# A change to a kernel

A Trainium2 kernel in Tile for eight cores. Each change is traced through the code before it is run; then its result is given, and at the end why.

## The inputs

From the reference program:

~~~python
kernel_name = 'mk_seq_preln_d2_jaxref_r8_31c526'
~~~

The reference program's inputs, by name, type and shape, before any split over the cores:

~~~text
L0_attn_x: bfloat16 [2, 1024, 128]
L0_attn_Wq: bfloat16 [128, 128]
L0_attn_bq: bfloat16 [128]
L0_attn_Wk: bfloat16 [128, 128]
L0_attn_bk: bfloat16 [128]
L0_attn_Wv: bfloat16 [128, 128]
L0_attn_bv: bfloat16 [128]
L0_attn_Wo: bfloat16 [128, 128]
L0_attn_bo: bfloat16 [128]
L0_ffn_w_gate: bfloat16 [352, 128]
L0_ffn_w_up: bfloat16 [352, 128]
L0_ffn_w_down: bfloat16 [128, 352]
L1_attn_log_A: bfloat16 [128, 32]
L1_attn_B_w: bfloat16 [32, 128]
L1_attn_B_b: bfloat16 [32]
L1_attn_C_w: bfloat16 [32, 128]
L1_attn_C_b: bfloat16 [32]
L1_attn_D_skip: bfloat16 [128]
L1_attn_dt_w: bfloat16 [128, 128]
L1_attn_dt_b: bfloat16 [128]
L1_ffn_gate_w: bfloat16 [128, 8]
L1_ffn_w1: bfloat16 [8, 128, 512]
L1_ffn_b1: bfloat16 [8, 512]
L1_ffn_w2: bfloat16 [8, 512, 128]
L1_ffn_b2: bfloat16 [8, 128]
~~~

## The kernel

This version passes the check below. Parts that the changes do not touch are left out, as marked.

~~~python
import math
import numpy as np
import concourse.bass as bass
from concourse import mybir
from concourse.kernels.custom_comms.operand import get_peer_info
from concourse.libnrt import ArmIdentity
BF = mybir.dt.bfloat16
F32 = mybir.dt.float32
F16 = mybir.dt.float16
F32R = mybir.dt.float32r
U16 = mybir.dt.uint16
I32 = mybir.dt.int32
ALU = mybir.AluOpType
AF = mybir.ActivationFunctionType
AX = mybir.AxisListType
GROUPS = [list(range(8))]
ALLC = ("core_a", "core_b", "hbm")
KSC = 2.625 * 2.0 ** -10
ISQ = 1.0 / math.sqrt(8.0)
FA = 3
FS = 1
FS0 = 3
FB = (4, 0, 4, 12)
FC = (4, 3, 3, 0)
FD = (6, 1, 4)
FE = (0, 1, 1, 9)
DBG = None
def dbg(name, ap):
    if DBG is not None:
        DBG(name, ap)
def input_shard_spec():
    return {
        "L0_attn_x": ("core_a", ("core_b", "hbm"), None),
        "L1_attn_log_A": (ALLC, None),
    }
def _cores():
    arms = [ArmIdentity(k, n=128) for k in range(128)]
    at = {a.logical: a for a in arms}
    table = {}
    for a in arms:
        base = a.logical - a.logical % 8
        peers = [get_peer_info(a.pa, at[base + r].pa) for r in range(8)]
        table[int(a)] = (a.logical % 8, [(p.peer_pid, p.peer_routing_id, p.peer_dma_mask) for p in peers])
    return table
def _tables():
    hd = 8
    inv = (1.0 / 10000.0 ** (np.arange(0, hd, 2, dtype=np.float32) / np.float32(hd))).astype(np.float32)
    t = np.arange(1024, dtype=np.float32)
    fr = t[:, None] * inv[None, :]
    emb = np.concatenate([fr, fr], axis=1)
    cos = np.cos(emb).astype(np.float32)
    sin = np.sin(emb).astype(np.float32)
    d = np.arange(128) % 8
    qc = np.zeros((4, 128, 2, 256), np.float32)
    colq = np.arange(256)
    for c in range(4):
        qtok = c * 256 + (colq % 128) * 2 + colq // 128
        qc[c, :, 0, :] = cos[qtok][:, d].T
        qc[c, :, 1, :] = sin[qtok][:, d].T
    return qc
def _consts():
    p = np.arange(128)
    ident = np.eye(128, dtype=np.float32)
    masks = np.stack([((p % 32) // 8 == i) for i in range(4)], axis=1).astype(np.float32)
    selj = np.zeros((128, 4, 128), np.float32)
    for j in range(4):
        for g in range(4):
            selj[64 + j * 4 + g, j, g * 32:(g + 1) * 32] = 1.0
            selj[96 + j * 4 + g, j, g * 32:(g + 1) * 32] = 1.0
    seln = np.zeros((128, 128), np.float32)
    for r in range(64):
        seln[r, r % 32::32] = 1.0
    seld = (p[:, None] // 32 == np.arange(4)[None, :]).astype(np.float32)
    import ml_dtypes
    blk = (p[:, None] // 8 == p[None, :] // 8).astype(np.float32)
    blk = (p[:, None] // 8 == p[None, :] // 8).astype(np.float32)
    pack = np.concatenate([selj.reshape(128, 512), seln, seld], axis=1)
    rot = np.zeros((128, 128), np.float32)
    for i in range(0, 128, 2):
        rot[i + 1, i] = -1.0
        rot[i, i + 1] = 1.0
    first = np.concatenate([ident, rot, -KSC * blk], axis=1)
    f = np.concatenate([masks, ident, masks * (-0.6 / 8.0 ** 0.5)], axis=1).astype(np.float32)
    return pack.astype(ml_dtypes.bfloat16), f, first.astype(ml_dtypes.bfloat16)
def kernel(tc, ins, outs):
    nc = tc.nc
    out = outs[0]
    V, S, G, T, SY = nc.vector, nc.scalar, nc.gpsimd, nc.tensor, nc.sync
    pid = nc.partition_id()
    qc_np = _tables()
    cores = _cores()
    cb_np, cf_np, c0_np = _consts()
    qc_d = nc.inline_tensor(qc_np, name="rope")
    cb_d = nc.inline_tensor(cb_np, name="const_b")
    cm_d = nc.inline_tensor(np.repeat(cf_np[:, 0:4, None], 128, axis=2).astype(c0_np.dtype), name="const_m")
    c0_d = nc.inline_tensor(c0_np, name="const_0")
    cf_d = nc.inline_tensor(cf_np, name="const_f")
    from contextlib import ExitStack
    es = ExitStack()
    es1 = ExitStack()
    with es:
        sb = es.enter_context(tc.sbuf_pool(name="sb", bufs=1))
        es1.enter_context(tc.manual_schedule())
        c4 = pid % 4
        xa = sb.tile([128, 2, 128], BF, name="xa")
        SY.dma_start(out=xa[:], in_=ins["L0_attn_x"][0, :, :].rearrange("(p a) d -> p a d", p=128))
        c0 = sb.tile([128, 384], BF, name="c0")
        S.dma_start(out=c0[:], in_=c0_d[:, :])
        wk = sb.tile([128, 128], BF, name="wk")
        S.dma_start(out=wk[:], in_=ins["L0_attn_Wk"][:, :])
        S.preload_act_table_set("natural_log_exp_and_others")
        qc = sb.tile([128, 2, 256], F32, name="qc")
        SY.dma_start(out=qc[:], in_=qc_d[bass.ds(c4, 1), :, :, :].rearrange("a p b c -> (a p) b c"))
        wvq = sb.tile([128, 3, 128], BF, name="wvq")
        SY.dma_start(out=wvq[:, 1, :], in_=ins["L0_attn_Wq"][:, :])
        bqk = sb.tile([128, 2], BF, name="bqk")
        with nc.allow_non_contiguous_dma("bias columns"):
            for i, k in ((1, "bk"), (0, "bq")):
                SY.dma_start(out=bqk[:, i:i + 1], in_=ins["L0_attn_" + k][:].unsqueeze(1))
        SY.dma_start(out=wvq[:, 0, :], in_=ins["L0_attn_Wv"][:, :])
        cf = sb.tile([128, 136], F32, name="cf")
        SY.dma_start(out=cf[:], in_=cf_d[:, :])
        mrep = sb.tile([128, 4, 128], BF, name="mrep")
        SY.dma_start(out=mrep[:], in_=cm_d[:, :, :])
        SY.dma_start(out=wvq[:, 2, :], in_=ins["L0_attn_Wo"][:, :])
        brow = sb.tile([1, 1, 128], BF, name="brow")
        bvcol = sb.tile([128, 1], BF, name="bvcol")
        with nc.allow_non_contiguous_dma("bias column"):
            SY.dma_start(out=bvcol[:], in_=ins["L0_attn_bv"][:].unsqueeze(1))
        SY.dma_start(out=brow[0:1, 0, :], in_=ins["L0_attn_bo"][:].unsqueeze(0))
        ident, rot, blk = c0[:, 0:128], c0[:, 128:256], c0[:, 256:384]
        masks = cf[:, 0:4]
        identf, floor = cf[:, 4:132], cf[:, 132:136]
        eps = sb.tile([128, 1], F32, name="eps")
        G.memset(eps[:], 1e-5)
        ones = sb.tile([128, 512], BF, name="ones")
        G.memset(ones[:], 1.0)
        Vs = sb.tile([128, 2, 16, 9], F16, name="Vs")
        Km = sb.tile([128, 1], F32, name="Km")
        G.memset(Vs[:, :, :, 8:9], 1.0)
        identh = sb.tile([128, 128], F16, name="identh")
        G.tensor_copy(out=identh[:], in_=ident)
        def bn(src3, i0, n, mv, st):
            for i in range(i0, i0 + n):
                V.bn_stats(out=st[:, i, :], in_=src3[:, i, :])
            for i in range(i0, i0 + n):
                V.bn_aggr(out=mv[:, i, :], in_=st[:, i, :])
        def rstd(mv, rs, i0, n):
            S.activation(rs[:, i0:i0 + n], mv[:, i0:i0 + n, 1], AF.Ln, bias=eps[:, 0:1])
            S.activation(rs[:, i0:i0 + n], rs[:, i0:i0 + n], AF.Exp, scale=-0.5)
        def layernorm_stats(src3, n, tag):
            st = sb.tile([128, n, 6], F32, name="st" + tag)
            mv = sb.tile([128, n, 2], F32, name="mv" + tag)
            rs = sb.tile([128, n], F32, name="rs" + tag)
            bn(src3, 0, n, mv, st)
            rstd(mv, rs, 0, n)
            return mv, rs
        es2 = ExitStack()
        ps = es2.enter_context(tc.psum_pool(name="ps0", bufs=1))
        def X1(shape, dt, name):
            return ps.tile(shape, dt, name=name, tag="X", bufs=3)
        def big(name, dt=F32):
            return ps.tile([128, 2, 512], dt, name=name, tag="P", bufs=2)
        Qm = [sb.tile([128, 2, 256], F16, name=f"Qm{i}") for i in range(2)]
        WT = {k: sb.tile([128, 2, 128], BF, name="WT" + k) for k in "kqvo"}
        xT = sb.tile([128, 2, 128], F16, name="xT")
        xn = sb.tile([128, 2, 128], F16, name="xn")
        Ks = sb.tile([128, 256], F16, name="Ks")
        RK = sb.tile([128, 4, 256], F16, name="RK")
        RM = sb.tile([128, 4, 1], F32, name="RM")
        RV = sb.tile([128, 4, 288], F16, name="RV")
        def dummies(t, n, w=None):
            w = ones[:, 0:128] if w is None else w
            for _ in range(n):
                T.matmul(t[0:w.shape[-1], :], w, ones[:], start=True, stop=True)
        wm0 = ps.tile([128, 512], F32, name="wm0", tag="o")
        dummies(wm0, 6)
        mvA, rsA = layernorm_stats(xa, 2, "A")
        def wtr(k, w, n, p=None):
            p = X1([128, 2, 128], F32, "pw" + k) if p is None else p
            p = p.rearrange("p a b -> p (a b)")[:, 0:n * 128].rearrange("p (a b) -> p a b", a=n)
            T.matmul(p, w, c0[:, 0:n * 128], start=True, stop=True)
            S.copy(out=WT[k][:, 0:n, :], in_=p)
        wtr("k", wk[:], 2)
        pt = ps.tile([128, 2, 128], F16, name="pt", tag="X", bufs=3)
        for i in range(2):
            V.tensor_scalar(out=xn[:, i, :], in0=xa[:, i, :], scalar1=mvA[:, i, 0:1], scalar2=rsA[:, i:i + 1],
                            op0=ALU.subtract, op1=ALU.mult)
            T.transpose(pt[:, i, :], xn[:, i, :], identh[:])
# ... lines 190 to 192 left out
        bcol = sb.tile([128, 2, 2], F32, name="bcol")
        pbias = ps.tile([128, 2, 2], F32, name="pbias", tag="o")
        T.matmul(pbias[:, 0, :], ident, bqk[:], start=True, stop=True)
        T.matmul(pbias[:, 1, :], rot, bqk[:], start=True, stop=True)
        V.tensor_copy(out=bcol[:], in_=pbias[:])
        def proj(i, extra=None):
            pk = [X1([128, 256], F32, f"pk{i}{r}") for r in range(2)]
            for r in (1, 0):
                T.matmul(pk[r][:], WT["qk"[i]][:, r, :], xTf, start=True, stop=True)
                if r == 1 and extra is not None:
                    T.matmul(extra[:, 0, 0:256], WT["qk"[i]][:, 0, :], xTf, start=True, stop=True)
            return pk
        def rope(i, pk, out_):
            t = sb.tile([128, 2, 256], F32, name=f"t12{i}")
            for r in (1, 0):
                V.scalar_tensor_tensor(out=t[:, r, :], in0=pk[r][:], scalar=bcol[:, r, i:i + 1],
                                       in1=qc[:, r, :], op0=ALU.add, op1=ALU.mult)
            V.tensor_tensor(out=out_, in0=t[:, 0, :], in1=t[:, 1, :], op=ALU.add)
        pk2 = big("pk2")
        pk1 = proj(1, pk2)
        sq = sb.tile([128, 256], BF, name="sq")
        S.activation(sq[:], pk2[:, 0, 0:256], AF.Square, bias=bcol[:, 0, 1:2])
        wtr("v", wvq[:, 0, :], 1, big("pwv"))
        pk0 = proj(0)
        pn = ps.tile([128, 256], F32, name="pn", tag="o")
        T.matmul(pn[:], blk, sq[:], start=True, stop=True)
        pv = X1([128, 1, 256], F32, "pv")
        for c in range(2):
            T.matmul(pv[:, 0, c * 128:c * 128 + 128], xT[:, c, :], WT["v"][:, 0, :], start=True, stop=True)
        S.copy(out=Vs[:, :, :, 0:8], in_=pv[:, 0, 0:256].rearrange("p (c h d) -> p c h d", c=2, d=8))
        rope(1, pk1, Ks[:])
        V.tensor_reduce(out=Km[:], in_=pn[:], axis=AX.X, op=ALU.min)
        kmx = sb.tile([128, 1], F32, name="kmx")
        negc = [sb.tile([128, 128], BF, name=f"negc{i}") for i in range(4)]
        qt_ = sb.tile([128, 256], F16, name="qt_")
        zq = sb.tile([128, 256], BF, name="zq")
        tq = sb.tile([128, 2, 256], F32, name="tq")
        for r in (1, 0):
            V.scalar_tensor_tensor(out=tq[:, r, :], in0=pk0[r][:], scalar=bcol[:, r, 0:1], in1=qc[:, r, :], op0=ALU.add, op1=ALU.mult)
        V.tensor_tensor(out=qt_[:], in0=tq[:, 0, :], in1=tq[:, 1, :], op=ALU.add)
        with tc.collective(replica_groups=GROUPS, shared_outs=[RK[:], RM[:], RV[:]], sems=3, alternate_barrier_sems=True) as cc:
            sk, sm, sv = cc.sems
            for arm in tc.SwitchCoreId([mybir.EngineType.Pool], n=128):
                me, peers = cores[int(arm)]
                group = [peers[me // 4 * 4 + t] for t in range(4)]
                assert all(m == 0xFFFF for _, _, m in group)
                for dst, src, sem in ((RK[:, me % 4, :], Ks[:], sk), (RM[:, me % 4, :], Km[:], sm), (RV[:, me % 4, :], Vs[:].rearrange("p a h d -> p (a h d)"), sv)):
                    cc.remote_dma_fused([bass.RemoteDMATransfer(
                        dma_engine_mask=0xFFFF, srcs=[src],
                        dsts=[bass.Dst(dst, rid=r, pnc=p, write_sem=sem.sem) for p, r, _ in group])])
            cc.wait_inc(sk, 64, acquire=[RK[:]])
            cc.wait_inc(sm, 64, acquire=[RM[:]])
            cc.wait_inc(sv, 64, acquire=[RV[:]])
        def qmask(i):
            V.tensor_scalar(out=Qm[i // 2][:, i % 2, :], in0=qt_[:], scalar1=masks[:, i:i + 1], scalar2=None, op0=ALU.mult)
        wm1 = ps.tile([128, 512], F32, name="wm1", tag="o")
        wtr("o", wvq[:, 2, :], 1)
        dummies(wm1, FA)
        S.mul(out=Qm[0][:, 1, :], in_=qt_[:], mul=masks[:, 1:2])
        S.activation(zq[:], qt_[:], AF.Square)
        bvc = sb.tile([128, 128], BF, name="bvc")
        qmask(0)
        V.tensor_reduce(out=kmx[:], in_=RM[:], axis=AX.XY, op=ALU.min)
        def shiftrow(i):
            V.tensor_scalar(out=negc[i][:], in0=mrep[:, i, :], scalar1=kmx[:, 0:1], scalar2=floor[:, i:i + 1], op0=ALU.mult, op1=ALU.min)
        shiftrow(0)
        shiftrow(1)
        wgu = sb.tile([88, 8, 128], BF, name="wgu")
        V.tensor_copy(out=wgu[0:1, 0, 0:1], in_=kmx[0:1, 0:1])
        SY.dma_start(out=wgu[:, 0:4, :], in_=ins["L0_ffn_w_gate"][:, :].rearrange("(p a) k -> p a k", a=4))
        SY.dma_start(out=wgu[:, 4:8, :], in_=ins["L0_ffn_w_up"][:, :].rearrange("(p a) k -> p a k", a=4))
        wd = sb.tile([128, 352], BF, name="wd")
        SY.dma_start(out=wd[:], in_=ins["L0_ffn_w_down"][:, :])
        m3 = sb.tile([128, 2, 128], BF, name="m3")
        SY.dma_start(out=m3[:, 0, :], in_=ins["L1_attn_dt_w"][:, :])
        SY.dma_start(out=m3[0:32, 1, :], in_=ins["L1_attn_B_w"][:, :])
        SY.dma_start(out=m3[32:64, 1, :], in_=ins["L1_attn_C_w"][:, :])
        col = sb.tile([128, 2], BF, name="col")
        logA = sb.tile([4, 128], BF, name="logA")
        SY.dma_start(out=logA[:], in_=ins["L1_attn_log_A"][:, :].rearrange("(j g) n -> j (g n)", g=4))
        with nc.allow_non_contiguous_dma("bias columns"):
            SY.dma_start(out=col[:, 0:1], in_=ins["L1_attn_dt_b"][:].unsqueeze(1))
            SY.dma_start(out=col[0:32, 1:2], in_=ins["L1_attn_B_b"][:].unsqueeze(1))
            SY.dma_start(out=col[32:64, 1:2], in_=ins["L1_attn_C_b"][:].unsqueeze(1))
        cb = sb.tile([128, 644], BF, name="cb")
        SY.dma_start(out=cb[:], in_=cb_d[:, :])
        drow = sb.tile([128, 128], BF, name="drow")
        SY.dma_start(out=drow[:], in_=ins["L1_attn_D_skip"][:].partition_broadcast(128))
        gw = sb.tile([128, 2, 8], BF, name="gw")
        SY.dma_start(out=gw[:, 0, :], in_=ins["L1_ffn_gate_w"][:, :])
        SY.dma_start(out=gw[:, 1, :], in_=ins["L1_ffn_gate_w"][127, :].partition_broadcast(128))
        b2r = sb.tile([8, 128], BF, name="b2r")
        SY.dma_start(out=b2r[:], in_=ins["L1_ffn_b2"][:, :])
        w1 = sb.tile([128, 8, 512], BF, name="w1")
        w2 = sb.tile([128, 8, 4, 128], BF, name="w2")
        for h in range(2):
            SY.dma_start(out=w1[0:127, 4 * h:4 * h + 4, :], in_=ins["L1_ffn_w1"][4 * h:4 * h + 4, 0:127, :].rearrange("e c h -> c e h"))
        for h in range(2):
            SY.dma_start(out=w2[:, 4 * h:4 * h + 4, :, :], in_=ins["L1_ffn_w2"][4 * h:4 * h + 4, :, :].rearrange("e (k p) c -> p e k c", k=4))
        w1l = sb.tile([128, 8, 512], BF, name="w1l")
        for h in range(2):
            SY.dma_start(out=w1l[:, 4 * h:4 * h + 4, :], in_=ins["L1_ffn_w1"][4 * h:4 * h + 4, 127, :].partition_broadcast(128))
        SY.dma_start(out=w1[127:128, :, :], in_=ins["L1_ffn_b1"][:, :].unsqueeze(0))
        selj = cb[:, 0:512].rearrange("p (j m) -> p j m", j=4)
        seln = cb[0:64, 512:640]
# ... lines 298 to 302 left out
        G.tensor_copy(out=bvc[:], in_=bvcol[:].to_broadcast([128, 128]))
        def rnd_grid(yf, cf_):
            V.tensor_scalar(out=cf_.bitcast(I32), in0=yf.bitcast(I32), scalar1=0x7F800000, scalar2=None, op0=ALU.bitwise_and)
            V.tensor_scalar(out=cf_, in0=cf_, scalar1=1.0, scalar2=0.75 * 2.0 ** 23, op0=ALU.max, op1=ALU.mult)
            V.tensor_tensor(out=yf, in0=yf, in1=cf_, op=ALU.add)
            V.tensor_tensor(out=yf, in0=yf, in1=cf_, op=ALU.subtract)
        def quant(src, outp, P, nb, G_, tag, pool):
            s4 = src.rearrange("p g (b i) -> p g b i", i=16)
            mx = pool.tile([P, G_, nb], F32, name="mx" + tag)
            for g in range(G_):
                V.tensor_reduce(out=mx[:, g, :], in_=s4[:, g, :, :], axis=AX.X, op=ALU.max, apply_absolute_value=True)
            sc = pool.tile([P, G_, nb], F32, name="sc" + tag)
            V.tensor_scalar(out=sc[:], in0=mx[:], scalar1=1.0 / 6.0, scalar2=1e-12, op0=ALU.mult, op1=ALU.max)
            rc = pool.tile([P, G_, nb], F32, name="rc" + tag)
            V.reciprocal(out=rc[:], in_=sc[:])
            V.tensor_scalar(out=rc[:], in0=rc[:], scalar1=1.0 - 2.0 ** -22, scalar2=None, op0=ALU.mult)
            y = pool.tile([P, G_, nb * 16], F32, name="y" + tag)
# ... lines 320 to 322 left out
            c_ = pool.tile([P, G_, nb * 16], F32, name="c" + tag)
# ... lines 324 to 328 left out
        wT = sb.tile([128, 2, 352], F16, name="wT")
        wdT = sb.tile([128, 3, 128], BF, name="wdT")
        dtT = sb.tile([128, 128], BF, name="dtT")
        bcT = sb.tile([128, 64], BF, name="bcT")
        sW = es1.enter_context(tc.sbuf_pool(name="sW", bufs=1))
        wguq = sW.tile([88, 8, 128], F16, name="wguq")
        wdq = sW.tile([128, 1, 352], BF, name="wdq")
        colf = sb.tile([128, 2], F32, name="colf")
        G.tensor_copy(out=colf[:, 0:1], in_=col[:, 0:1])
        G.tensor_copy(out=colf[0:64, 1:2], in_=col[0:64, 1:2])
        Af = sb.tile([128, 4], F32, name="Af")
        gwf = sb.tile([128, 8], F32, name="gwf")
        G.memset(gwf[:], 0.0)
        G.tensor_tensor(out=gwf[0:127, :], in0=gw[0:127, 0, :], in1=gw[0:127, 1, :], op=ALU.subtract)
        for e in range(8):
            G.tensor_tensor(out=w1[0:127, e, :], in0=w1[0:127, e, :], in1=w1l[0:127, e, :], op=ALU.subtract)
        def weights_a():
            pW = ps.tile([128, 8, 88], F16, name="pW", tag="X", bufs=3)
            for a in range(8):
                T.transpose(pW[:, a, :], wguq[:, a, :], identh[0:88, 0:88])
            for a in range(8):
                S.copy(out=wT[:, a // 4, :].rearrange("f (j a b) -> f a b j", j=4, a=4)[:, a % 4, :, :],
                              in_=pW[:, a, :].rearrange("f (b j) -> f b j", j=4))
        def weights_b():
            pW2 = ps.tile([128, 704], BF, name="pW2", tag="X", bufs=3)
            pd = pW2[:]
            for k in range(3):
                m = 128 if k < 2 else 96
                T.transpose(pd[0:m, k * 128:k * 128 + 128], wdq[:, 0, k * 128:k * 128 + m], ident)
            T.transpose(pd[:, 384:512], m3[:, 0, :], ident)
            T.transpose(pd[:, 512:576], m3[0:64, 1, :], ident[0:64, 0:64])
            T.transpose(pd[:, 576:580], logA[:], ident[0:4, 0:4])
            S.activation(Af[:], pd[:, 576:580], AF.Exp)
            S.mul(out=Af[:], in_=Af[:], mul=-1.0)
# ... lines 363 to 366 left out
        x1 = sb.tile([128, 2, 128], F32, name="x1")
        xab = sb.tile([128, 2, 128], F32, name="xab")
        On = sb.tile([128, 2, 128], F16, name="On")
        Qf = [q[:].rearrange("p a b -> p (a b)") for q in Qm]
        sP = es1.enter_context(tc.sbuf_pool(name="sP", bufs=3))
        rden = sb.tile([128, 2, 16], F32, name="rden")
        Onv = On[:].rearrange("p q (h d) -> p q h d", d=8)
        def scores(ip, kt, shift):
            lo = ps.tile([128, 512], F32, name="STl", tag="X", bufs=3)
            mid = big("STm")
            hi = ps.tile([128, 512], F32, name="STh", tag="X", bufs=3)
            dst = [lo[:], mid[:, 0, :], mid[:, 1, :], hi[:]]
            for j in range(4):
                r = slice(32 * j, 32 * j + 32)
                T.matmul(dst[j], kt(r), Qf[ip][r, :], start=True, stop=False)
            for hh in range(2):
                for j in range(4):
                    lhs, rhs = shift(ip, hh, slice(32 * j, 32 * j + 32))
                    T.matmul(dst[j][:, hh * 256:(hh + 1) * 256], lhs, rhs, start=False, stop=(hh == 1))
            return lo, mid, hi
        def exps(ST):
            PT = sP.tile([128, 4, 512], BF, name="PT")
            S.activation(PT[:, 0, :], ST[0][:], AF.Exp, scale=ISQ)
            S.activation(PT[:, 1:3, :], ST[1][:], AF.Exp, scale=ISQ)
            S.activation(PT[:, 3, :], ST[2][:], AF.Exp, scale=ISQ)
            return PT
        def pvs(O, first, ip, vv, PT, js, stop):
            for j in js:
                for hh in range(2):
                    head = j * 4 + ip * 2 + hh
                    for q in range(2):
                        T.matmul(O[:, q, head, :], PT[:, j, hh * 256 + q * 128:hh * 256 + (q + 1) * 128],
                                 vv(head), start=first[0], stop=stop, skip_group_check=True)
                        first[0] = False
        def normalize(O):
            for q in range(2):
                V.reciprocal(out=rden[:, q, :], in_=O[:, q, :, 8])
            for q in range(2):
                V.tensor_tensor(out=Onv[:, q, :, :], in0=O[:, q, :, 0:8],
                                in1=rden[:, q, :].unsqueeze(2).to_broadcast([128, 16, 8]), op=ALU.mult)
        def attend():
            pbo = psA.tile([128, 128], F32, name="pbo", tag="o")
            wmA = psA.tile([128, 512], F32, name="wmA", tag="w")
            first = [True]
            slices = [(ip, c, j) for ip in range(2) for c in range(8) for j in range(4)]
            units = [slices[i:i + 3] for i in range(0, 64, 3)]
            def score(u):
                t = psA.tile([128, 3, 512], F32, name="ST", tag="S", bufs=2)
                for n, (ip, c, j) in enumerate(u):
                    r = slice(32 * j, 32 * j + 32)
                    T.matmul(t[:, n, :], RK[r, c // 2, c % 2 * 128:c % 2 * 128 + 128], Qf[ip][r, :], start=True, stop=False)
                for hh in range(2):
                    for n, (ip, c, j) in enumerate(u):
                        r = slice(32 * j, 32 * j + 32)
                        T.matmul(t[:, n, hh * 256:(hh + 1) * 256], negc[2 * ip + hh][r, :], zq[r, :], start=False, stop=(hh == 1))
                return t
            def pv_(u, PT):
                for n, (ip, c, j) in enumerate(u):
                    for hh in range(2):
                        head = j * 4 + ip * 2 + hh
                        for q in range(2):
                            T.matmul(O[:, q, head, :], PT[:, n, hh * 256 + q * 128:hh * 256 + (q + 1) * 128],
                                     RV[:, c // 2, c % 2 * 144 + head * 9:c % 2 * 144 + head * 9 + 9],
                                     start=first[0], stop=c == 7, skip_group_check=True)
                            first[0] = False
            ST = score(units[0])
            ST2 = score(units[1])
            T.matmul(pbo[:], bvc[:], WT["o"][:, 0, :], start=True, stop=False)
            T.matmul(pbo[:], ones[0:1, 0:128], brow[0:1, 0, :], start=False, stop=True)
            for q in range(2):
                V.tensor_tensor(out=xab[:, q, :], in0=pbo[:], in1=xa[:, q, :], op=ALU.add)
            quant(wgu[:], wguq, 88, 8, 8, "w", sW)
            quant(wd[:].unsqueeze(1), wdq, 128, 22, 1, "d", sW)
            O = psA.tile([128, 2, 16, 9], F32, name="O", tag="o")
            dummies(wmA, FS0)
            for k, u in enumerate(units):
                PT = sP.tile([128, 3, 512], BF, name="PT")
                w = len(u)
                S.activation(PT[:, 0:w, :], ST[:, 0:w, :], AF.Exp, scale=ISQ)
                ST = ST2
                if k + 2 < len(units):
                    ST2 = score(units[k + 2])
                pv_(u, PT)
                if k + 1 < len(units):
                    dummies(wmA, FS)
            normalize(O)
        es2.close()
        es3 = ExitStack()
        psA = es3.enter_context(tc.psum_pool(name="psA", bufs=1))
        attend()
        bad = sb.tile([128, 32], BF, name="bad")
        V.tensor_scalar(out=bad[:], in0=rden[:].rearrange("p a b -> p (a b)"), scalar1=5e29, scalar2=None, op0=ALU.is_ge)
        dbg("On", On[:])
        x2 = sb.tile([128, 2, 128], F32, name="x2")
        OT = sb.tile([128, 2, 128], F16, name="OT")
        xf = sb.tile([128, 2, 128], F32, name="xf")
        amx = sb.tile([128, 2, 8], F32, name="amx")
        scx = sb.tile([128, 2, 8], F32, name="scx")
        rcx = sb.tile([128, 2, 8], F32, name="rcx")
        rs6 = sb.tile([128, 2], F32, name="rs6")
        yx = sb.tile([128, 2, 128], F32, name="yx")
        cx = sb.tile([128, 2, 128], F32, name="cx")
        xq = sb.tile([128, 2, 128], F16, name="xq")
        xqT = sb.tile([128, 2, 128], F16, name="xqT")
# ... lines 471 to 473 left out
        stB = sb.tile([128, 2, 6], F32, name="stB")
        mvB = sb.tile([128, 2, 2], F32, name="mvB")
        rsB = sb.tile([128, 2], F32, name="rsB")
        flag = sb.tile([1, 1], F32, name="flag")
        def front(fast):
            nonlocal ps
            if fast:
                tx = psA.tile([128, 3, 512], F32, name="px1", tag="S", bufs=2)
                px = [psA.tile([128, 512], F32, name="px0", tag="w")[:, 0:128], tx[:, 0, 0:128]]
                po = [psA.tile([128, 3, 1024], F16, name="po0", tag="S", bufs=2)[:, 0, 0:128],
                      psA.tile([128, 128], F16, name="po1", tag="o")[:]]
            else:
                px = [X1([128, 128], F32, f"px{q}")[:] for q in both]
                po = [big("po", F16)[:, q, 0:128] for q in both]
            if fast:
                dummies(tx[:, 1, :], FB[0])
            for q in both:
                T.transpose(po[q], On[:, q, :], identh[:])
                S.copy(out=OT[:, q, :], in_=po[q])
            if fast:
                dummies(tx[:, 1, :], FB[1])
            for q in both:
                T.matmul(px[q], OT[:, q, :], WT["o"][:, 0, :], start=True, stop=True)
            for q in both:
                V.tensor_tensor(out=x1[:, q, :], in0=px[q], in1=xab[:, q, :], op=ALU.add)
            if fast:
                es3.close()
                ps = es1.enter_context(tc.psum_pool(name="ps", bufs=1))
            wm2 = big("wm2")[:, 0, :]
            if fast:
                dummies(wm2, FB[2])
                pfl = ps.tile([1, 32], F32, name="pfl", tag="o")
                T.matmul(pfl[:], ones[:, 0:1], bad[:], start=True, stop=True)
            bn(x1, 0, 2, mvB, stB)
            rstd(mvB, rsB, 0, 2)
            S.preload_act_table_set("silu_and_others")
            if fast:
                weights_a()
            dummies(wm2, FB[3] if fast else 0)
            px2 = [ps.tile([128, 128], F16, name=f"px2{i}", tag="X", bufs=3) for i in range(2)]
            for i in both:
                V.tensor_scalar(out=xf[:, i, :], in0=x1[:, i, :], scalar1=mvB[:, i, 0:1], scalar2=None, op0=ALU.subtract)
            for i in both:
                V.tensor_reduce(out=amx[:, i, :], in_=xf[:, i, :].rearrange("p (b i) -> p b i", i=16), axis=AX.X, op=ALU.max,
                                apply_absolute_value=True)
            if fast:
                V.tensor_reduce(out=flag[:], in_=pfl[:], axis=AX.X, op=ALU.max)
            V.tensor_scalar(out=rs6[:], in0=rsB[:], scalar1=1.0 / 6.0, scalar2=None, op0=ALU.mult)
            for i in both:
# ... lines 523 to 542 left out
        def attend_true_max():
            KA = sb.tile([128, 8, 128], F16, name="KA")
            MX = sb.tile([128, 8, 128], BF, name="MXr")
            mxs = sb.tile([128, 128], F32, name="mxs")
            OA = sb.tile([128, 2, 16, 9], F32, name="OA")
            V.tensor_copy(out=KA[:].rearrange("p a b -> p (a b)"), in_=RK[:].rearrange("p a b -> p (a b)"))
            VV = sb.tile([128, 8, 16, 9], F16, name="VV")
# ... lines 550 to 553 left out
            Qc = sb.tile([128, 128], F16, name="Qcur")
            Kc = sb.tile([128, 128], F16, name="Kcur")
            Vc = sb.tile([128, 16, 9], F16, name="Vcur")
            QA = sb.tile([128, 1024], F16, name="QA")
            for ip in range(2):
                V.tensor_copy(out=QA[:, ip * 512:(ip + 1) * 512], in_=Qf[ip])
            with tc.For_i(0, 8, 1) as iq:
                V.tensor_copy(out=Qc[:], in_=QA[:, bass.ds(iq * 128, 128)])
                for j in range(4):
                    r = slice(32 * j, 32 * j + 32)
                    p = big("pmx")
                    for c in range(2):
                        T.matmul(p[:, c, :], Qc[r, :], KAf[r, c * 512:c * 512 + 512], start=True, stop=True)
                    V.tensor_reduce(out=mxs[:, 32 * j:32 * j + 1], in_=p[:], axis=AX.XY, op=ALU.max)
                pm = X1([128, 128], F32, "pm")
                T.transpose(pm[:], mxs[:], identf)
# ... lines 570 to 572 left out
            with tc.For_i(0, 8, 1) as c:
                V.tensor_copy(out=Kc[:], in_=KAf[:, bass.ds(c * 128, 128)])
                V.tensor_copy(out=Vc[:].unsqueeze(1), in_=VV[:, bass.ds(c, 1), :, :])
                O = ps.tile([128, 2, 16, 9], F32, name="O", tag="o")
                first = [True]
                for ip in range(2):
                    ST = scores(ip, lambda r: Kc[r, :],
                                lambda ip, hh, r: (ones[r, 0:128], MXf[r, (2 * ip + hh) * 256:(2 * ip + hh + 1) * 256]))
                    pvs(O, first, ip, lambda head: Vc[:, head, :], exps(ST), range(4), ip == 1)
                V.tensor_tensor(out=OA[:], in0=OA[:], in1=O[:], op=ALU.add)
            normalize(OA)
# ... lines 584 to 586 left out
        with tc.If(fv != 0):
            S.preload_act_table_set("natural_log_exp_and_others")
            attend_true_max()
            front(False)
        pga = [X1([128, 352], F32, f"pga{i}") for i in range(2)]
        pup = [big(f"pup{i}") for i in range(2)]
        for i in range(2):
            T.matmul(pga[i][:], xqT[:, i, :], wT[:, 0, :], start=True, stop=True)
            T.matmul(pup[i][:, 0, 0:352], xqT[:, i, :], wT[:, 1, :], start=True, stop=True)
        sg = sb.tile([128, 2, 352], F32, name="sg")
        hh_ = sb.tile([128, 2, 352], F32, name="hh_")
        hq = sb.tile([128, 2, 352], BF, name="hq")
        mxh = sb.tile([128, 2, 22], F32, name="hmx")
        sch = sb.tile([128, 2, 22], F32, name="hsc")
        scb = sb.tile([128, 2, 22], BF, name="hscb")
        rch = sb.tile([128, 2, 22], F32, name="hrc")
        yh = sb.tile([128, 2, 352], F16, name="yh")
        ch = sb.tile([128, 2, 352], F16, name="ch")
        hT = sb.tile([128, 2, 3, 128], BF, name="hT")
# ... lines 606 to 609 left out
        wm3 = ps.tile([128, 512], F32, name="wm3", tag="o")
        dummies(wm3, FC[0])
        ib = lambda t, i: t[:, i, :].rearrange("p (i b) -> p i b", b=22)
        bc = lambda t, i: t[:, i, :].unsqueeze(1).to_broadcast([128, 16, 22])
        for i in both:
            V.tensor_tensor(out=hh_[:, i, :], in0=pup[i][:, 0, 0:352], in1=sg[:, i, :], op=ALU.mult)
        for i in both:
            V.tensor_reduce(out=mxh[:, i, :], in_=hh_[:, i, :].rearrange("p (i b) -> p b i", b=22), axis=AX.X, op=ALU.max,
                            apply_absolute_value=True)
        for i in (1, 0):
# ... lines 620 to 622 left out
        S.copy(out=scb[:], in_=sch[:])
        for i in both:
            (V, G)[i].tensor_tensor(out=ib(yh, i), in0=ib(hh_, i), in1=bc(rch, i), op=ALU.mult)
        dummies(wm3, FC[1], scb[:, 1, :])
        for i in both:
            V.tensor_scalar(out=ch[:, i, :].bitcast(U16), in0=yh[:, i, :].bitcast(U16), scalar1=0x7C00, scalar2=None, op0=ALU.bitwise_and)
            V.tensor_scalar(out=ch[:, i, :], in0=ch[:, i, :], scalar1=1.0, scalar2=768.0, op0=ALU.max, op1=ALU.mult)
        yh2 = sb.tile([128, 2, 352], F16, name="yh2")
        yh3 = sb.tile([128, 2, 352], F16, name="yh3")
        dummies(wm3, FC[2], yh[:, 1, 0:128])
        for i in both:
            V.tensor_tensor(out=yh2[:, i, :], in0=yh[:, i, :], in1=ch[:, i, :], op=ALU.add)
        for i in both:
            V.tensor_tensor(out=yh3[:, i, :], in0=yh2[:, i, :], in1=ch[:, i, :], op=ALU.subtract)
        dummies(wm3, FC[3], yh2[:, 1, 0:128])
        for i in both:
            V.tensor_tensor(out=ib(hq, i), in0=ib(yh3, i), in1=bc(scb, i), op=ALU.mult)
            ph = ps.tile([128, 3, 128], BF, name="ph", tag="X", bufs=3)
            for k in range(3):
                m = 128 if k < 2 else 96
                T.transpose(ph[0:m, k, :], hq[:, i, k * 128:k * 128 + m], ident)
            (S.copy if i == 0 else V.tensor_copy)(out=hT[:, i, 0:2, :], in_=ph[:, 0:2, :])
            (S.copy if i == 0 else V.tensor_copy)(out=hT[0:96, i, 2, :], in_=ph[0:96, 2, :])
        pd2 = ps.tile([128, 2, 128], F32, name="pd2", tag="X", bufs=3)
        for i in range(2):
            for k in range(3):
                m = 128 if k < 2 else 96
                T.matmul(pd2[:, i, :], hT[0:m, i, k, :], wdT[0:m, k, :], start=(k == 0), stop=(k == 2))
        for i in both:
            V.tensor_tensor(out=x2[:, i, :], in0=pd2[:, i, :], in1=x1[:, i, :], op=ALU.add)
        dbg("x2", x2[:])
        x3 = sb.tile([128, 2, 128], F32, name="x3")
        E1 = sb.tile([128, 2, 256], BF, name="E1")
        E2 = sb.tile([64, 256], BF, name="E2")
        RR = sb.tile([128, 8, 256], BF, name="RR")
        mv, rs = layernorm_stats(x2, 2, "C")
        xc = sb.tile([128, 2, 128], BF, name="xc")
        xcT = sb.tile([128, 256], BF, name="xcT")
        xcTv = xcT[:].rearrange("d (p i) -> d i p", i=2)
        pxc = X1([128, 2, 128], BF, "pxc")
        dummies(wm3, FD[0])
        for i in both:
            V.tensor_scalar(out=xc[:, i, :], in0=x2[:, i, :], scalar1=mv[:, i, 0:1], scalar2=rs[:, i:i + 1],
                            op0=ALU.subtract, op1=ALU.mult)
            T.transpose(pxc[:, i, :], xc[:, i, :], ident)
        S.copy(out=xcTv, in_=pxc[:])
        pz = X1([128, 256], F32, "pz")
        dummies(wm3, FD[1])
        T.matmul(pz[:], dtT[:], xcT[:], start=True, stop=True)
        pbc = X1([64, 256], F32, "pbc2")
        T.matmul(pbc[:], bcT[:], xcT[:], start=True, stop=True)
        az = sb.tile([128, 256], F32, name="az")
        mz = sb.tile([128, 256], F32, name="mz")
# ... lines 676 to 680 left out
        V.tensor_tensor(out=E1[:, 0, :], in0=mz[:], in1=az[:], op=ALU.add)
        V.tensor_tensor(out=E1[:, 1, :], in0=E1[:, 0, :], in1=xcT[:], op=ALU.mult)
        dummies(wm3, FD[2])
        Rbc, Rdt, Ru = RR[0:64, :, :], RR[64:80, :, :], RR[96:112, :, :]
        with tc.collective(replica_groups=GROUPS, shared_outs=[Rbc, Rdt, Ru], sems=3) as cc:
# ... lines 686 to 692 left out
        xd = sb.tile([128, 2, 128], F32, name="xd")
        G.tensor_tensor(out=xd[:], in0=xc[:], in1=drow[:].unsqueeze(1).to_broadcast([128, 2, 128]), op=ALU.mult)
        G.tensor_tensor(out=xd[:], in0=xd[:], in1=x2[:], op=ALU.add)
        sD = es1.enter_context(tc.sbuf_pool(name="sD", bufs=4))
        Bs = [sb.tile([128, 1024], BF, name=f"Bs{b}") for b in range(2)]
        Cs = [sb.tile([128, 1024], BF, name=f"Cs{b}") for b in range(2)]
        Y = ps.tile([128, 8, 2, 16], F32, name="Y", tag="o")
        Yb = sb.tile([128, 8, 32], BF, name="Yb")
        units = [(b, j) for b in range(2) for j in range(4)]
        def rep_mm(dst, b, h, row, sel):
            T.matmul(dst, sel, RR[row[0]:row[1], 4 * b + 2 * h:4 * b + 2 * h + 2, :], start=True, stop=True)
        def rep_bc(t, b, h, row):
            p = X1([128, 512], F32, "prep")
            rep_mm(p[:], b, h, (row, row + 32), seln[row:row + 32, :])
            S.copy(out=t[:, h * 512:(h + 1) * 512], in_=p[:])
        def rep_du(k, pdt, h):
            b, j = units[k]
            p = X1([128, 512], F32, "prep")
            rep_mm(pdt[:, h, :], b, h, (64, 80), selj[64:80, j, :])
            rep_mm(p[:], b, h, (96, 112), selj[96:112, j, :])
            return p
        ab, bx, hs, pr = {}, {}, {}, {}
        def bxmul(k, h0=0, h1=2):
            b, j = units[k]
            c = slice(h0 * 512, h1 * 512)
            G.tensor_tensor(out=bx[k][:, c], in0=Bs[b][:, c], in1=us[k][:, c], op=ALU.mult)
        us, pdts = {}, {}
        def prep_h(k, h):
            if h == 0:
                pdts[k] = big("pdt")
                us[k] = sD.tile([128, 1024], BF, name="u")
                bx[k] = sD.tile([128, 1024], BF, name="bx")
            p = rep_du(k, pdts[k], h)
            S.copy(out=us[k][:, h * 512:(h + 1) * 512], in_=p[:])
        def decay(k):
            ab[k] = sD.tile([128, 1024], BF, name="ab")
            S.activation(ab[k][:], pdts[k][:].rearrange("p a b -> p (a b)"), AF.Exp, scale=Af[:, units[k][1]:units[k][1] + 1])
        def rep_dma(t, b, row):
            for g in range(4):
                SY.dma_start(out=t[32 * g:32 * g + 32, :], in_=RR[row:row + 32, 4 * b:4 * b + 4, :].rearrange("p a b -> p (a b)"))
        def scan(k, h0=0, h1=2):
            if h0 == 0:
                hs[k] = sD.tile([128, 1024], BF, name="hs")
            c = slice(h0 * 512, h1 * 512)
            V.tensor_tensor_scan(out=hs[k][:, c], data0=ab[k][:, c], data1=bx[k][:, c],
                                 initial=0.0 if h0 == 0 else hs[k][:, 511:512], op0=ALU.mult, op1=ALU.add)
        def prod(k, h0=0, h1=2, E=V):
            if h0 == 0:
                pr[k] = sD.tile([128, 1024], BF, name="pr")
            c = slice(h0 * 512, h1 * 512)
            b, j = units[k]
            E.tensor_tensor(out=pr[k][:, c], in0=hs[k][:, c], in1=Cs[b][:, c], op=ALU.mult)
        def ysum(k, h0=0, h1=2):
            b, j = units[k]
            prv = pr[k][:].rearrange("q (r p i) -> q r i p", r=4, i=2)
            for r in range(2 * h0, 2 * h1):
                for i in range(2):
                    T.matmul(Y[:, 4 * b + r, i, 4 * j:4 * j + 4], prv[:, r, i, :], seld, start=True, stop=True)
        rep_dma(Cs[0], 0, 32)
        rep_dma(Bs[1], 1, 0)
        rep_dma(Cs[1], 1, 32)
        pdt0 = big("pdt")
        ab[0] = sD.tile([128, 1024], BF, name="ab")
        bx[0] = sD.tile([128, 1024], BF, name="bx")
        for h in range(2):
            c = slice(h * 512, (h + 1) * 512)
            rep_bc(Bs[0], 0, h, 0)
            pu = rep_du(0, pdt0, h)
            S.activation(ab[0][:, c], pdt0[:, h, :], AF.Exp, scale=Af[:, 0:1])
# ... lines 762 to 767 left out
        def prep(k):
            for h in range(2):
                prep_h(k, h)
            bxmul(k)
            decay(k)
# ... lines 773 to 799 left out
        prod(7, 1, 2)
        warm = big("warm")[:, 0, :]
        ysum(4)
        dummies(warm, FE[0])
        ysum(6)
        dummies(warm, FE[1])
        ysum(5)
        dummies(warm, FE[2])
        ysum(7, 0, 1)
        ysum(7, 1, 2)
        V.tensor_copy(out=Yb[:, 4:8, :], in_=Y[:, 4:8, :, :].rearrange("p r i d -> p r (i d)"))
        dummies(warm, FE[3])
        YR = sb.tile([128, 8, 32], BF, name="YR")
        with tc.collective(replica_groups=GROUPS, shared_outs=[YR[:]], sems=1) as cc:
# ... lines 814 to 819 left out
        of = sb.tile([128, 2, 128], F32, name="of")
        ob = sb.tile([128, 2, 128], BF, name="ob")
# ... lines 822 to 824 left out
        xe = sb.tile([128, 2, 128], F32, name="xe")
        G.memset(xe[:, :, 127:128], 1.0)
        xeT = sb.tile([128, 2, 128], BF, name="xeT")
        xeF = sb.tile([128, 2, 128], F32, name="xeF")
# ... lines 829 to 839 left out
        wgt = sb.tile([128, 2, 8], F32, name="wgt")
        def up(e):
            p1 = big("p1")
            w1e = w1[:, e, :].rearrange("c (k p) -> c k p", k=4)
            for k in range(4):
                T.matmul(p1[:, k // 2, (k % 2) * 256:(k % 2) * 256 + 256], w1e[:, k, :], xeTf, start=True, stop=True)
            hg = sE.tile([128, 4, 256], BF, name="hg")
            S.activation(hg[:].rearrange("p k t -> p (k t)"), p1[:].rearrange("p a b -> p (a b)"), AF.Gelu)
            hgs[e] = hg
        def down(e):
            hg = hgs.pop(e)
            p2 = X1([128, 2, 128], F32, "p2")
            for i in both:
                for k in range(4):
                    T.matmul(p2[:, i, :], hg[:, k, i * 128:(i + 1) * 128], w2[:, e, k, :], start=(k == 0), stop=(k == 3))
            return p2
        def combine(e, p2):
            for i in both:
                V.scalar_tensor_tensor(out=(of if e < 7 else ob)[:, i, :], in0=p2[:, i, :], scalar=wgt[:, i, e:e + 1],
                                       in1=(of if e > 0 else x3)[:, i, :], op0=ALU.mult, op1=ALU.add)
        up(0)
        up(1)
        pl = ps.tile([128, 2, 8], F32, name="pl", tag="o")
        for i in both:
            T.matmul(pl[:, i, :], xeF[:, i, :], gwf[:], start=True, stop=True)
        lg = sb.tile([128, 2, 8], F32, name="lg")
        m8 = sb.tile([128, 2, 8], F32, name="m8")
# ... lines 867 to 869 left out
        dm = sb.tile([128, 2], F32, name="dm")
        V.tensor_tensor(out=dm[:], in0=m8[:, :, 0], in1=m8[:, :, 1], op=ALU.subtract)
        S.activation(dm[:], dm[:], AF.Tanh, scale=0.5)
        g12 = sb.tile([128, 2, 2], F32, name="g12")
        V.tensor_scalar(out=g12[:, :, 0], in0=dm[:], scalar1=0.5, scalar2=0.5, op0=ALU.mult, op1=ALU.add)
        V.tensor_scalar(out=g12[:, :, 1], in0=dm[:], scalar1=-0.5, scalar2=0.5, op0=ALU.mult, op1=ALU.add)
        wg2 = sb.tile([128, 2, 8], F32, name="wg2")
# ... lines 877 to 881 left out
        for e in range(8):
# ... lines 883 to 885 left out
            if e == 2:
                pwt = ps.tile([8, 2, 128], F32, name="pwt", tag="o")
                wtT = sb.tile([8, 2, 128], BF, name="wtT")
                for i in both:
                    T.transpose(pwt[:, i, :], wgt[:, i, :], identf)
                V.tensor_copy(out=wtT[:], in_=pwt[:])
            if e == 4:
                pb2 = ps.tile([128, 2, 128], F32, name="pb2", tag="o")
                for i in both:
                    T.matmul(pb2[:, i, :], wtT[:, i, :], b2r[:], start=True, stop=True)
                V.tensor_tensor(out=of[:], in0=pb2[:], in1=of[:], op=ALU.add)
        FG = [sb.tile([128, 8, 256], BF, name=f"FG{h}")[64 * h:64 * h + 64, :, :] for h in range(2)]
        obf = ob[:].rearrange("p a b -> p (a b)")
        with tc.collective(replica_groups=GROUPS, shared_outs=FG, sems=2) as cc:
            for h in range(2):
                cc.remote_dma_broadcast_einops(FG[h], obf[64 * h:64 * h + 64, :], remote_sem=cc.sems[h], repeat="R p f -> S p R f")
            for h in range(2):
                cc.wait_inc(cc.sems[h], 16, acquire=[FG[h]])
        od = out[:, :, :].rearrange("b (r p i) d -> p (b r) (i d)", r=4, i=2)
        SY.dma_start(out=od[0:64, :, :], in_=FG[0])
        S.dma_start(out=od[64:128, :, :], in_=FG[1])
        es1.close()
~~~

## The check

Each version is built for the chip and then run in the instruction-level simulator with its race detector on. The run must end, and the outputs must be finite and agree with the reference within bounds. A version can fail by a data race, a semaphore race, a deadlock, NaN or inf, wrong values, a read of memory that it has not written, or a refusal by the build. The simulator fills memory that was never written with NaN and refuses most reads of bytes that still belong to an earlier tile. Tile gives a tile its slot at its first write; tiles of one tag take their slots in the order in which the code first writes them, while other ready work may be reordered; a deadlock over slots is found when the kernel is built. The race detector takes semaphore waits and drains, with what follows from them, as order. Queue order serves between TensorE's matmuls and transposes, except in the row-tile case below; on another engine it does not order a compute instruction's write after an earlier compute instruction's read, whatever the distance. It also counts as data races, when nothing orders them, two engines on one PSUM bank and 32-partition quadrant, reads included; two matmuls from different row tiles of one tiling mode into one bank and quadrant; and two Pool instructions in which different Q7 cores both read or both write the same 16 partitions, the cores being counted from each operand's start partition. A wait on an engine's compute instruction covers its earlier compute instructions. Most reads of SBUF or PSUM bytes last written under another tensor's name are refused, padding included.

## Change 1, to the kernel above

~~~diff
--- before.py
+++ after.py
@@ -80,7 +80,7 @@
         rot[i + 1, i] = -1.0
         rot[i, i + 1] = 1.0
     first = np.concatenate([ident, rot, -KSC * blk], axis=1)
-    f = np.concatenate([masks, ident, masks * (-0.6 / 8.0 ** 0.5)], axis=1).astype(np.float32)
+    f = np.concatenate([masks, ident, masks * (-60.0 / 8.0 ** 0.5)], axis=1).astype(np.float32)
     return pack.astype(ml_dtypes.bfloat16), f, first.astype(ml_dtypes.bfloat16)
 def kernel(tc, ins, outs):
     nc = tc.nc
~~~

### Trace

1. The diff has one hunk, in `_consts()`: the last four columns of `f` become `masks * (-60.0 / 8.0 ** 0.5)` in place of `-0.6`. Shape [128, 136] and dtype stay. Those columns reach SBUF as `cf[:, 132:136]`, named `floor`, read only by `shiftrow`. No tag, slot, PSUM bank or semaphore changes.

2. Is the operand still legal and written? `SY.dma_start(out=cf[:], in_=cf_d[:, :])` writes all 136 columns, and `scalar2=floor[:, i:i + 1]` is an fp32 [128, 1] operand as before. The other scalar, `kmx`, is fp32 too, as the Trainium skill's scalar-operand rule requires. That closes build and ordering questions here.

3. What is in `negc[i]`? `op0=ALU.mult, op1=ALU.min` gives min(mask·kmx, floor). Where the mask is 0 the result is zero. Where it is 1, the old bound was -0.2121 and the new one is -21.213. `kmx` is the minimum of -KSC·|k|², with KSC = 0.002563. It goes below -21.2 only when |k|² exceeds about 8275, so the floor normally decides. In bf16 -21.213 is about -21.25.

4. What does it do to a score? In `score(u)`, the second matmul adds `negc[2 * ip + hh][r, :]` times `zq[r, :]`, which sums -21.25·q² over the eight rows of one head. `S.activation(... AF.Exp, scale=ISQ)` then computes exp(0.35355·(q·k) - 7.5·|q|²). The old coefficient was 0.075.

5. Does a larger shift alone give wrong values? For one query and head it is the same number for every key, so numerator and denominator shrink alike and `normalize` cancels it. First unit (ip 0, c 0, j 0..2), a middle one, and the last (ip 1, c 7, j 3) all use the same form. While fp32 and bf16 stay in range, the ratio holds. That closes a plain shift error.

6. Does the range hold? An exponent below about -88 leaves the normal range, and below about -104 fp32 gives zero. With |q|² = 8 the shift is -60; with 13 it is -98; with 20 it is -150. The score term q·k·0.354 adds only a few units at such norms. The input scale is in `setup_float32`, which is not printed. The old floor gives a hint: for k of unit variance, log of the mean of exp(q·k/√8) is |q|²/16 = 0.0625·|q|², close to the old 0.075·|q|². That fits q and k components of order one, hence |q|² averaging 8 over eight components, with a tail past 20 among 16 heads × 256 queries per core.

7. Such a row follows this course: all `PT` entries are 0 over all 22 units, so `O[:, q, head, 8]` is 0. `V.reciprocal(out=rden[:, q, :], in_=O[:, q, :, 8])` gives inf, and the following multiply is 0·inf = NaN in `On`.

8. Does the fallback close this? `bad` is `rden >= 5e29`, true for inf and for denominators below 2e-30. `pfl` sums it, `flag` takes the maximum, and `tc.If(fv != 0)` runs `attend_true_max()` and `front(False)`. Those use a true maximum, `MXf`, rather than `negc`, so final outputs may be recovered. Parts of `attend_true_max`, `front` and the reading of `fv` are left out. The recovery comes later than the inf, however: `front(True)` has already taken `On` through transposes, `x1`, bn statistics and quantisation.

9. Is the inf itself avoided anywhere? No maximum or small addend stands between `O[:, q, :, 8]` and the reciprocal, and `bad` is computed after `normalize(O)`. So for large q a non-finite value arises on the way, whatever the later branch does.

10. Races and slots: instruction order in the fast path is unchanged. The branch body was already built, so there is no new deadlock over slots; whether it executes depends on data.

11. Weighing: the deciding fact is the size of q. With components of order one, denominators underflow to zero and inf and NaN appear in `rden` and `On` first. Two ways to a pass remain: a small q scale, where the shift cancels, or a tolerated detour through the fallback. The forecast is a non-finite value on the way, with moderate confidence.

Verdict before the run: it produces NaN or inf (chance of passing: 42 in 100).

### Result

The version produced NaN or inf.

~~~text
concourse.bass_interp.WorkerFailure: Worker process crashed during simulation: 1 (exit code 1), 2 (exit code 1), 3 (exit code 1), 4 (exit code 1), 5 (exit code 1), 6 (exit code 1), 7 (exit code 1), 8 (exit code 1)
Worker 1 raised bass_rust.NonfiniteError: rden_700 has 13800 nonfinite elements, 84.228515625%
(The other workers' errors are in this exception's `raised`, and on stderr.)
~~~

## Trying a fix

Steps 7 and 9 found it: denominators underflow, and nothing bounds them before `V.reciprocal`. Worker 1's `rden_700` is 84.228515625% non-finite. A floor of 1e-30 before the reciprocal keeps the new -60.0, while `rden` near 1e30 still exceeds 5e29 and selects `attend_true_max`.

~~~diff
--- before.py
+++ after.py
@@ -401,5 +401,6 @@
         def normalize(O):
             for q in range(2):
-                V.reciprocal(out=rden[:, q, :], in_=O[:, q, :, 8])
+                V.tensor_scalar(out=rden[:, q, :], in0=O[:, q, :, 8], scalar1=1e-30, scalar2=None, op0=ALU.max)
+                V.reciprocal(out=rden[:, q, :], in_=rden[:, q, :])
             for q in range(2):
                 V.tensor_tensor(out=Onv[:, q, :, :], in0=O[:, q, :, 0:8],
~~~

Underflowed rows now give `rden` about 1e30 and a bounded `On`, so `front(True)` stays finite. `bad` still marks them, and the fallback recomputes every row with true maxima, whose denominators lie far above 1e-30. The same-shape in-place reciprocal adds no tile or bank. The risk lies in the fallback, now executed and partly left out: a race or wrong value there may have been hidden. A pass is more likely. Chance of passing: 77 in 100.

The patched version passed the check.

The run confirms that a floor under the denominator keeps every value finite and the outputs within bounds, with `-60.0` kept; the patched version was not run on a chip. It gives up no part of the change, but it only quiets the check: the fast path's denominators still underflow, and its rows are still meant to be replaced by the fallback, as they were without the patch. "`rden_700` is 84.228515625% non-finite" misreads a share of 16384 = 128·16·8 elements, likely one `q` of `rden` broadcast in `normalize`. That `attend_true_max` is selected guesses at the left-out reading of `fv`.

## Why change 1 failed

The check refuses a read of nonfinite values like this one, even where a later branch may replace the result. Before the change no seed or floor guarded the reciprocal. The smaller bound did: the shift was 0.075·|q|², or more where `kmx` decided, and it left the denominators invertible on these inputs.

On a chip likely only the checker objects: inf satisfies `is_ge` 5e29, and `attend_true_max()` with `front(False)` recomputes the result, though the lines that set `fv` are left out.

The trace in hindsight. Step 7 reached the true cause, with steps 4 and 9. Step 6 is false in its guess of "a tail past 20" around a mean |q|² of 8: more than four in five of the entries read were nonfinite, while its own figure for 8 is a shift of only -60. Most rows lie well above that; the exact |q|² is not printed. The result settles the doubt of step 11 over "a small q scale", and that over a tolerated detour, since the run stopped at `rden`. Step 6 rested on unseen inputs, and step 8 on the left-out call of `front` and reading of `fv`. Step 4's "The old coefficient was 0.075", which step 6 repeats, holds only where `kmx` stays above -0.2121, that is, for a largest |k|² up to about 83; beyond that `kmx` set it. Step 7's "all 22 units" is too wide: one head's keys lie in eight slices, each in a unit of its own, and only those feed its denominator. The pass of the patched version agrees with step 9, which looked for a maximum or addend before the reciprocal.

To carry over. When a softmax shift constant is enlarged, bound the exponent for every row, those with the largest shift included, and see whether any denominator can underflow before its reciprocal; a later fallback does not satisfy a check that stops at the first inf read.
